# A change to a kernel

A Trainium2 kernel in Tile for eight cores. Each change is traced through the code before it is run; then its result is given, and at the end why.

## The inputs

From the reference program:

~~~python
kernel_name = 'mk_seq_preln_d2_jaxref_r8_7c849b'
~~~

The reference program's inputs, by name, type and shape, before any split over the cores:

~~~text
L0_attn_x: bfloat16 [2, 1024, 512]
L0_attn_Wq: bfloat16 [512, 512]
L0_attn_Wk: bfloat16 [512, 128]
L0_attn_Wv: bfloat16 [512, 128]
L0_attn_Wo: bfloat16 [512, 512]
L0_ffn_kernel: bfloat16 [512, 512]
L0_ffn_bias: bfloat16 [512]
L1_attn_qkv_w: bfloat16 [12288, 512]
L1_attn_out_w: bfloat16 [512, 4096]
L1_attn_gate_w: bfloat16 [4096, 512]
L1_attn_norm_w: bfloat16 [4096]
L1_ffn_W: bfloat16 [512, 512]
L1_ffn_b: bfloat16 [512]
L1_ffn_A: bfloat16 [64, 512]
L1_ffn_B: bfloat16 [512, 64]
L1_ffn_gate_w: bfloat16 [4, 512]
L1_ffn_gate_b: bfloat16 [4]
~~~

## The kernel

This version passes the check below. Parts that the changes do not touch are left out, as marked.

~~~python
import numpy as np
import ml_dtypes
# ... lines 3 to 8 stand in the diff
AX = mybir.AxisListType
G8 = [list(range(8))]
ALLC = ("core_a", "core_b", "hbm")
def input_shard_spec():
    return {
        "L0_attn_Wq": (None, ALLC),
        "L0_attn_Wk": (None, ALLC),
        "L0_attn_Wv": (None, ALLC),
        "L1_attn_qkv_w": (ALLC, None),
        "L1_attn_gate_w": (ALLC, None),
        "L1_attn_out_w": (None, ALLC),
        "L1_attn_norm_w": (ALLC,),
# ... lines 21 to 23 left out
def _tables():
# ... lines 25 to 28 left out
    rope = np.stack(
        [np.concatenate([cos16, sin16], 0), np.concatenate([cos16, cos16], 0), np.concatenate([sin16, sin16], 0)], 1
    )
    rope = np.tile(rope, (4, 1, 1))
# ... lines 33 to 44 left out
    tri = (diff >= 0).astype(np.float64)
    return (
# ... lines 47 to 49 left out
        _bf(np.concatenate([np.eye(128), tri], 1)),
    )
def kernel(tc, ins, outs):
    nc = tc.nc
    out = outs[0]
    rope_np, dec_np, sm_np, id_np = _tables()
    rope_d = nc.inline_tensor(rope_np, name="rope_tab")
    dec_d = nc.inline_tensor(dec_np, name="decay_tab")
    sm_d = nc.inline_tensor(sm_np, name="decay_small")
    id_d = nc.inline_tensor(id_np, name="ident_tri")
    x_d = ins["L0_attn_x"]
    pid = nc.sync.partition_id()
    import contextlib
# ... lines 63 to 69 stand in the diff
        def mm(shape=(128, 512), dt=F32, tag="mm"):
            return ps.tile(list(shape), dt, name=tag, tag=tag, bufs=PSB[tag])
        def r4(shape, name):
            return rp.tile(list(shape), BF, name=name, tag="r4")
        def load(name, shape, src, eng=nc.sync, dt=BF):
            t = cst.tile(shape, dt, name=name)
            eng.dma_start(out=t[:], in_=src)
            return t
        es.enter_context(
            tc.manual_schedule(
                engines={
                    mybir.EngineType.PE,
                    mybir.EngineType.Activation,
                    mybir.EngineType.DVE,
                    mybir.EngineType.Pool,
                    mybir.EngineType.SP,
                }
# ... lines 87 to 128 stand in the diff
        dsm = cst.tile([128, 8], F32, name="dsm")
# ... lines 130 to 138 stand in the diff
        nc.sync.dma_start(out=ag_n[0:64, :], in_=ins["L1_ffn_A"][:, :])
        nc.sync.dma_start(out=ag_n[64:68, :], in_=ins["L1_ffn_gate_w"][:, :])
        lb_n = load("lb_n", [128, 4, 64], ins["L1_ffn_B"].rearrange("(o p) r -> p o r", p=128))
        bias1 = load("bias1", [1, 512], ins["L1_ffn_b"].rearrange("(o n) -> o n", o=1))
        gb = load("gb", [1, 4], ins["L1_ffn_gate_b"].rearrange("(o n) -> o n", o=1))
# ... lines 144 to 222 stand in the diff
                    nc.tensor.matmul(
                        pvv[:, b, :], lhsT=xT[:, k, 128 * b : 128 * b + 128], rhs=wv[:, k, :], start=(k == 0), stop=(k == 3)
                    )
# ... lines 226 to 235 stand in the diff
                    for j in range(4):
                        nc.tensor.matmul(
                            po[:, q, j, :],
                            lhsT=pt[:, j, 128 * q : 128 * q + 128],
                            rhs=VA[bt, hk][:, ck, 0:17],
                            start=(c == 0 and q == 0 and j == 0),
                            stop=(c == nch - 1 and q == 3 and j == 3),
                            skip_group_check=True,
                        )
            prev = None
            for c in range(nch):
                hk, ck = divmod(c, 4)
                off = max(0, 128 * c - 512 * h)
                pt = r4([128, 4, 512], "a_pt")
                for j in range(4):
                    sp = mm(tag="s")
                    nc.tensor.matmul(
                        sp[:, off:512],
                        lhsT=KT[bt, hk][32 * j : 32 * j + 32, 128 * ck : 128 * ck + 128],
                        rhs=qt[32 * j : 32 * j + 32, off:512],
                        start=True,
                        stop=True,
                        tile_position=(32 * j, 0),
                    )
                    nc.scalar.activation(pt[:, j, off:512], sp[:, off:512], ACT.Exp, scale=0.25)
                    if j == 3 and hk == h:
                        nc.gpsimd.tensor_tensor(
                            out=pt[:, :, off : off + 128],
                            in0=pt[:, :, off : off + 128],
                            in1=tri.unsqueeze(1).to_broadcast([128, 4, 128]),
                            op=ALU.mult,
# ... lines 267 to 272 stand in the diff
            yield
            rc = wk2.tile([128, 4, 4], F32, name="a_rc")
            nc.vector.reciprocal(out=rc[:], in_=po[:, :, :, 16])
            ao = wk2.tile([128, 4, 4, 16], BF, name="a_ao", bufs=1)
# ... lines 277 to 282 stand in the diff
                    rec[:],
                    ao[:].rearrange("p b j d -> p b (j d)"),
                    remote_sem=cc.sems[0],
                    rearrange="R (S a) b c -> S (b a) R c",
                )
                cc.wait_inc(cc.sems[0], inc, acquire=[rec[:]])
            REC[bt, h] = rec
            yield
        x2t = {bt: cst.tile([128, 512], F32, name=f"x2_{bt}") for bt in range(2)}
        lb = cst.tile([64, 512], BF, name="lb")
        def norm_bf(src, sl, name, res, eps=1e-5):
            st = wk2.tile([128, 6], F32, name=name + "_st")
            mv = wk2.tile([128, 2], F32, name=name + "_mv")
            nc.vector.bn_stats(out=st[sl, :], in_=src)
            nc.vector.bn_aggr(out=mv[sl, :], in_=st[sl, :])
            r = rstd_of(mv[sl, 1:2], eps, sl, 1)
            yield
            y = wk2.tile([128, 512], BF, name=name + "_y", bufs=1)
            nc.vector.tensor_scalar(
                out=y[sl, :], in0=src, scalar1=mv[sl, 0:1], scalar2=r[sl, 0:1], op0=ALU.subtract, op1=ALU.mult
            )
            res.append(y)
        def stage_b(bt, h):
            rec = REC[bt, h]
            sl = slice(64 * h, 64 * h + 64)
            pt = mm((128, 4, 64), BF)
# ... lines 309 to 320 left out
            def tr(y, name):
                pt = mm((128, 4, 64), BF)
                for k in range(4):
                    nc.tensor.transpose(pt[:, k, :], y[sl, 128 * k : 128 * k + 128], ident[sl, sl])
                yT = wk2.tile([128, 4, 64], BF, name=name, bufs=1)
                nc.vector.tensor_copy(out=yT[:], in_=pt[:])
                return yT
            res = []
# ... lines 329 to 333 left out
            nc.tensor.matmul(p2[sl, :], lhsT=ones[0:1, 0:64], rhs=bias0[0:1, :], start=True, stop=False)
            for k in range(4):
                nc.tensor.matmul(p2[sl, :], lhsT=y1T[:, k, :], rhs=wf[:, k, :], start=False, stop=(k == 3))
            x2 = x2t[bt]
            nc.vector.tensor_tensor(out=x2[sl, :], in0=p2[sl, :], in1=x1[sl, :], op=ALU.add)
            yield from norm_bf(x2[sl, :], sl, "b2", res)
            yield
            hS = tr(res[1], "b_hS")
            hT = r4([128, 8, 4, 4, 16], "b_hR")
            hv = hT[:].rearrange("p r k b a -> p r (k b a)")
            with tc.collective(replica_groups=G8, shared_outs=[hv], sems=1) as cc:
                inc = cc.remote_dma_broadcast_einops(
                    hv, hS[:].rearrange("p k t -> p (k t)"), remote_sem=cc.sems[0], repeat="R p f -> S p R f"
                )
                cc.wait_inc(cc.sems[0], inc, acquire=[hv])
# ... lines 349 to 369 stand in the diff
        def prep_out():
            owT_l = r4([128, 4, 512], "wtmp")
            nws = cst.tile([128, 4], F32, name="nws")
            nc.vector.tensor_scalar(out=nws[:], in0=nw[:], scalar1=0.5, scalar2=None, op0=ALU.mult)
            for j in range(4):
                pt = mm((128, 4, 128), BF)
                for o in range(4):
                    nc.tensor.transpose(pt[:, o, :], ow_n[:, o, 128 * j : 128 * j + 128], ident)
                nc.vector.tensor_scalar(
                    out=owT_l[:, j, :],
                    in0=pt[:].rearrange("p o c -> p (o c)"),
                    scalar1=nws[:, j : j + 1],
                    scalar2=None,
# ... lines 383 to 395 stand in the diff
                for k in range(4):
                    nc.tensor.transpose(pt[:, k, :], w1_n[:, o, 128 * k : 128 * k + 128], ident)
                nc.vector.tensor_copy(out=w1T[:, :, 128 * o : 128 * o + 128], in_=pt[:])
                yield
            pt = mm((128, 4, 68), BF)
            for k in range(4):
                nc.tensor.transpose(pt[:, k, :], ag_n[:, 128 * k : 128 * k + 128], ident[0:68, 0:68])
            nc.vector.tensor_copy(out=agT[:], in_=pt[:])
            yield
            pt = mm((64, 4, 128), BF)
            for o in range(4):
# ... lines 407 to 413 stand in the diff
            bt, h, c = n // 8, (n // 4) % 2, n % 4
            hC = HC[bt, h][:, c].rearrange("p k r a -> p k (r a)")
            T = {}
# ... lines 417 to 431 stand in the diff
                if name == "vn":
                    for k in range(4):
                        nc.tensor.matmul(
                            sp[:], lhsT=hC[:, k], rhs=wT[:, k, 2].rearrange("p j d -> p (j d)"), start=(k == 0), stop=(k == 3)
                        )
                else:
                    w = {"qT": wT[:, :, 0], "kT": wT[:, :, 1], "tg": gT[:]}[name]
                    for j in range(4):
                        for k in range(4):
                            nc.tensor.matmul(
                                sp[:, 128 * j : 128 * j + 128], lhsT=w[:, k, j, :], rhs=hC[:, k], start=(k == 0), stop=(k == 3)
                            )
                act(name, sp)
            first = h == 0 and c == 0
            last = h == 1 and c == 3
            def chain():
# ... lines 448 to 462 left out
                if not last:
                    pt = mm((128, 4, 128), BF, tag="ch")
# ... lines 465 to 472 left out
                po = mm((128, 4, 128), tag="ch")
# ... lines 474 to 504 left out
                if c == 3:
                    gb_ = gbuf[bt][:, h]
                    sr = ssr[bt][64 * h : 64 * h + 64, :].unsqueeze(2)
                    with tc.collective(replica_groups=G8, shared_outs=[gb_, sr], sems=1) as cc:
                        i1 = cc.remote_dma_broadcast_einops(
                            sr, sss[:], remote_sem=cc.sems[0], rearrange="R (S a) b c -> S (b a) R c"
                        )
                        i2 = cc.remote_dma_broadcast_einops(
                            gb_,
                            gs[:].rearrange("p s j b a -> p s (j b a)"),
                            remote_sem=cc.sems[0],
                            rearrange="R p S f -> S p R f",
                        )
# ... lines 518 to 600 stand in the diff
            for _ in range(n):
                if next(g, "end") == "end":
                    return False
            return True
# ... lines 605 to 648 stand in the diff
            for i, name in enumerate(("vn", "kT", "qT", "tg")):
                if n < 16:
                    unit(name)
# ... lines 652 to 664 stand in the diff
~~~

## The check

Each version is built for the chip and then run in the instruction-level simulator with its race detector on. The run must end, and the outputs must be finite and agree with the reference within bounds. A version can fail by a data race, a semaphore race, a deadlock, NaN or inf, wrong values, a read of memory that it has not written, or a refusal by the build. The simulator fills memory that was never written with NaN and refuses most reads of bytes that still belong to an earlier tile. Tile gives a tile its slot at its first write; tiles of one tag take their slots in the order in which the code first writes them, while other ready work may be reordered; a deadlock over slots is found when the kernel is built.

## Change 1, to the kernel above

~~~diff
--- before.py
+++ after.py
@@ -3,6 +3,8 @@
 from concourse import mybir
 import concourse.bass as bass
 F32 = mybir.dt.float32
+I32 = mybir.dt.int32
+ET = mybir.EngineType
 BF = mybir.dt.bfloat16
 ACT = mybir.ActivationFunctionType
 ALU = mybir.AluOpType
@@ -63,7 +65,7 @@
     with contextlib.ExitStack() as es:
         cst = es.enter_context(tc.sbuf_pool(name="cst", bufs=1))
         wk2 = es.enter_context(tc.sbuf_pool(name="wk2", bufs=2))
-        rp = es.enter_context(tc.sbuf_pool(name="rp", bufs=14))
+        rp = es.enter_context(tc.sbuf_pool(name="rp", bufs=13))
         wk3 = es.enter_context(tc.sbuf_pool(name="wk3", bufs=4))
         ps = es.enter_context(tc.psum_pool(name="ps", bufs=1))
         PSB = {"s": 2, "acc": 1, "qk": 2, "ch": 2, "mm": 1}
@@ -87,42 +89,49 @@
             )
         )
         xt = {}
-        def load_x(bt, h):
+        def load_x(bt, h, parts=1):
             t = r4([128, 4, 512], "x_in")
-            nc.sync.dma_start(out=t[:], in_=x_d[bt, 512 * h : 512 * h + 512, :].rearrange("(b p) d -> p b d", p=128))
+            w = 4 // parts
+            for i in range(parts):
+                lo = 512 * h + 128 * w * i
+                nc.sync.dma_start(
+                    out=t[:, w * i : w * i + w, :], in_=x_d[bt, lo : lo + 128 * w, :].rearrange("(b p) d -> p b d", p=128)
+                )
             xt[bt, h] = t
-        load_x(0, 0)
-        wq = load("wq", [128, 4, 64], ins["L0_attn_Wq"].rearrange("(k p) n -> p k n", p=128), nc.scalar)
-        wk = load("wk", [128, 4, 16], ins["L0_attn_Wk"].rearrange("(k p) n -> p k n", p=128), nc.scalar)
-        wv = load("wv", [128, 4, 16], ins["L0_attn_Wv"].rearrange("(k p) n -> p k n", p=128), nc.scalar)
-        idt = load("idt", [128, 256], id_d[:, :])
-        ident, tri = idt[:, 0:128], idt[:, 128:256]
-        rope = cst.tile([128, 2, 3, 512], BF, name="rope")
-        nc.sync.dma_start(out=rope[:, 0], in_=rope_d[:, :, 0:512])
-        load_x(0, 1)
-        nc.sync.dma_start(out=rope[:, 1], in_=rope_d[:, :, 512:1024])
-        wo = load("wo", [128, 4, 512], ins["L0_attn_Wo"].rearrange("(k p) n -> p k n", p=128))
-        xres = {bt: cst.tile([128, 512], BF, name=f"xres{bt}") for bt in range(2)}
-        def load_xres(bt):
-            for h in range(2):
-                for b in range(4):
-                    p = 64 * h + 16 * b
-                    v = x_d[bt, 512 * h + 128 * b : 512 * h + 128 * b + 128, :].rearrange("(s a) d -> s a d", s=8)
-                    nc.sync.dma_start(
-                        out=xres[bt][p : p + 16, :], in_=v[bass.ds(pid, 1), :, :].rearrange("s a d -> (s a) d")
-                    )
-        load_xres(0)
-        wf = load("wf", [128, 4, 512], ins["L0_ffn_kernel"].rearrange("(k p) n -> p k n", p=128))
-        bias0 = load("bias0", [1, 512], ins["L0_ffn_bias"].rearrange("(o n) -> o n", o=1))
         wn = []
-        for j in range(4):
+        def load_wn(j):
             t = r4([128, 4, 512], "wtmp")
             nc.sync.dma_start(
                 out=t[:, 0:3, :], in_=ins["L1_attn_qkv_w"][384 * j : 384 * j + 384, :].rearrange("(c p) d -> p c d", p=128)
             )
             nc.sync.dma_start(out=t[:, 3, :], in_=ins["L1_attn_gate_w"][128 * j : 128 * j + 128, :])
             wn.append(t)
+        load_x(0, 0, 4)
+        wq = load("wq", [128, 4, 64], ins["L0_attn_Wq"].rearrange("(k p) n -> p k n", p=128), nc.scalar)
+        wk = load("wk", [128, 4, 16], ins["L0_attn_Wk"].rearrange("(k p) n -> p k n", p=128), nc.scalar)
+        wv = load("wv", [128, 4, 16], ins["L0_attn_Wv"].rearrange("(k p) n -> p k n", p=128), nc.scalar)
+        idt = load("idt", [128, 256], id_d[:, :])
+        ident, tri = idt[:, 0:128], idt[:, 128:256]
+        load_wn(0)
+        rope = cst.tile([128, 2, 3, 512], BF, name="rope")
+        nc.sync.dma_start(out=rope[:, 0], in_=rope_d[:, :, 0:512])
+        load_x(0, 1)
+        nc.sync.dma_start(out=rope[:, 1], in_=rope_d[:, :, 512:1024])
+        load_wn(1)
+        wo = load("wo", [128, 4, 512], ins["L0_attn_Wo"].rearrange("(k p) n -> p k n", p=128))
+        xres = {bt: cst.tile([128, 512], BF, name=f"xres{bt}") for bt in range(2)}
+        def load_xres(bt):
+            v = x_d[bt].rearrange("(hb s a) d -> s hb a d", s=8, a=16)
+            nc.sync.dma_start(out=xres[bt][:], in_=v[bass.ds(pid, 1)].rearrange("s hb a d -> (s hb) a d"))
+        load_xres(0)
         load_x(1, 0)
+        load_wn(2)
+        wf = load("wf", [128, 4, 512], ins["L0_ffn_kernel"].rearrange("(k p) n -> p k n", p=128))
+        bias0 = load("bias0", [1, 512], ins["L0_ffn_bias"].rearrange("(o n) -> o n", o=1))
+        load_wn(3)
+        ow_n = r4([128, 4, 512], "wtmp")
+        nc.sync.dma_start(out=ow_n[:], in_=ins["L1_attn_out_w"].rearrange("(o p) c -> p o c", p=128))
+        nw = load("nw", [128, 4], ins["L1_attn_norm_w"].rearrange("(j p) -> p j", p=128))
         load_x(1, 1)
         dec = cst.tile([128, 2, 4, 128], BF, name="dec")
         nc.sync.dma_start(out=dec[:], in_=dec_d[bass.ds(pid, 1), :, :, :, :].rearrange("c p t j n -> (c p) t j n"))
@@ -130,9 +139,6 @@
         nc.sync.dma_start(out=dsm[:], in_=sm_d[bass.ds(pid, 1), :, :].rearrange("c p j -> (c p) j"))
         dmask, qdec, kdec, bdec = dec[:, 0], dec[:, 1], dsm[:, 0:4], dsm[:, 4:8]
         load_xres(1)
-        ow_n = r4([128, 4, 512], "wtmp")
-        nc.sync.dma_start(out=ow_n[:], in_=ins["L1_attn_out_w"].rearrange("(o p) c -> p o c", p=128))
-        nw = load("nw", [128, 4], ins["L1_attn_norm_w"].rearrange("(j p) -> p j", p=128))
         w1_n = r4([128, 4, 512], "wtmp")
         nc.sync.dma_start(out=w1_n[:], in_=ins["L1_ffn_W"].rearrange("(o p) d -> p o d", p=128))
         ag_n = cst.tile([68, 512], BF, name="ag_n")
@@ -144,79 +150,119 @@
         mhalf = cst.tile([128, 4], F32, name="mhalf")
         nc.gpsimd.memset(mhalf[:], -0.5)
         ones = cst.tile([128, 128], BF, name="ones")
-        nc.gpsimd.memset(ones[:], 1.0)
+        nc.vector.memset(ones[:], 1.0)
+        bones = cst.tile([128, 4], BF, name="bones")
+        nc.vector.memset(bones[:], 0.0)
+        for j in range(4):
+            nc.vector.memset(bones[32 * j : 32 * j + 32, j : j + 1], 1.0)
         VA = {}
         for bt in range(2):
             for h in range(2):
                 VA[bt, h] = cst.tile([128, 4, 32], BF, name=f"va{bt}{h}")
-                nc.gpsimd.memset(VA[bt, h][:], 1.0)
-        wqp = cst.tile([128, 4, 4, 32], BF, name="wqp")
-        wq4 = wq[:].rearrange("p k (j d) -> p k j d", j=4)
+                nc.vector.memset(VA[bt, h][:], 1.0)
+        warm = r4([128, 512], "warm")
+        nc.vector.memset(warm[:], 0.0)
+        wqp = cst.tile([128, 16, 32], BF, name="wqp")
+        wq4 = wq[:].rearrange("p k (j d) -> p (k j) d", j=4)
         wkp = cst.tile([128, 2, 4, 8, 16], BF, name="wkp")
-        for k in range(4):
-            nc.vector.tensor_copy(out=wqp[:, k, :, 0:16], in_=wq4[:, k])
-            nc.vector.tensor_scalar(
-                out=wqp[:, k, :, 16:32:2], in0=wq4[:, k, :, 1::2], scalar1=-1.0, scalar2=None, op0=ALU.mult
-            )
-            nc.vector.tensor_copy(out=wqp[:, k, :, 17:32:2], in_=wq4[:, k, :, 0::2])
-        for k in range(4):
-            nc.vector.tensor_copy(out=wkp[:, 0, k], in_=wk[:, k, :].unsqueeze(1).to_broadcast([128, 8, 16]))
-            nc.vector.tensor_scalar(
-                out=wkp[:, 1, k, :, 0::2],
-                in0=wk[:, k, 1::2].unsqueeze(1).to_broadcast([128, 8, 8]),
-                scalar1=-1.0,
-                scalar2=None,
-                op0=ALU.mult,
-            )
-            nc.vector.tensor_copy(out=wkp[:, 1, k, :, 1::2], in_=wk[:, k, 0::2].unsqueeze(1).to_broadcast([128, 8, 8]))
+        nc.gpsimd.tensor_copy(out=wkp[:, 0], in_=wk[:].unsqueeze(2).to_broadcast([128, 4, 8, 16]))
+        nc.gpsimd.tensor_scalar(
+            out=wkp[:, 1, :, :, 0::2],
+            in0=wk[:, :, 1::2].unsqueeze(2).to_broadcast([128, 4, 8, 8]),
+            scalar1=-1.0,
+            scalar2=None,
+            op0=ALU.mult,
+        )
+        nc.gpsimd.tensor_copy(out=wkp[:, 1, :, :, 1::2], in_=wk[:, :, 0::2].unsqueeze(2).to_broadcast([128, 4, 8, 8]))
+        nc.gpsimd.tensor_copy(out=wqp[:, :, 0:16], in_=wq4)
+        nc.gpsimd.tensor_scalar(out=wqp[:, :, 16:32:2], in0=wq4[:, :, 1::2], scalar1=-1.0, scalar2=None, op0=ALU.mult)
+        nc.gpsimd.tensor_copy(out=wqp[:, :, 17:32:2], in_=wq4[:, :, 0::2])
         def rstd_of(mv, eps, sl, n):
             r = wk3.tile([128, 4], F32, name="rstd")
             nc.vector.tensor_scalar(out=r[sl, 0:n], in0=mv, scalar1=eps, scalar2=None, op0=ALU.add)
             nc.gpsimd.tensor_tensor(out=r[sl, 0:n], in0=r[sl, 0:n], in1=mhalf[sl, 0:n], op=ALU.pow)
             return r
-        KT, QT, REC, HC = {}, {}, {}, {}
-        def a_prep(bt, h):
+        def evict(eng, out, in_, scale=None):
+            if eng == "a":
+                nc.scalar.activation(out, in_, ACT.Copy, scale=1.0 if scale is None else scale)
+            elif scale is None:
+                nc.vector.tensor_copy(out=out, in_=in_)
+            else:
+                nc.vector.tensor_scalar(out=out, in0=in_, scalar1=scale, scalar2=None, op0=ALU.mult)
+        KT, QT, REC, HC, AO, KMX = {}, {}, {}, {}, {}, {}
+        def a_prep(bt, h, ev="vvvv"):
             x = xt[bt, h]
             st = wk2.tile([128, 4, 6], F32, name="a_st")
             mv = wk2.tile([128, 4, 2], F32, name="a_mv")
             for b in range(4):
                 nc.vector.bn_stats(out=st[:, b, :], in_=x[:, b, :])
                 nc.vector.bn_aggr(out=mv[:, b, :], in_=st[:, b, :])
-                yield
+                if b == 1:
+                    yield
             r = rstd_of(mv[:, :, 1], 1e-5, slice(0, 128), 4)
+            yield
+            xn = r4([128, 4, 512], "a_xn")
+            if "a" in ev:
+                nmr = wk2.tile([128, 4], F32, name="a_nmr")
+                nc.vector.scalar_tensor_tensor(
+                    out=nmr[:], in0=mv[:, :, 0], scalar=-1.0, in1=r[:, 0:4], op0=ALU.mult, op1=ALU.mult
+                )
+            for b in range(4):
+                if ev[b] == "a":
+                    nc.scalar.activation(
+                        xn[:, b, :], x[:, b, :], ACT.Identity, bias=nmr[:, b : b + 1], scale=r[:, b : b + 1]
+                    )
+                else:
+                    nc.vector.tensor_scalar(
+                        out=xn[:, b, :],
+                        in0=x[:, b, :],
+                        scalar1=mv[:, b, 0:1],
+                        scalar2=r[:, b : b + 1],
+                        op0=ALU.subtract,
+                        op1=ALU.mult,
+                    )
+                if b == 1:
+                    yield
             yield
             xT = r4([128, 4, 512], "a_xT")
             for b in range(4):
-                xn = wk2.tile([128, 512], BF, name="a_xn")
-                nc.vector.tensor_scalar(
-                    out=xn[:], in0=x[:, b, :], scalar1=mv[:, b, 0:1], scalar2=r[:, b : b + 1], op0=ALU.subtract, op1=ALU.mult
-                )
                 pt = mm((128, 4, 128), BF, tag="qk")
                 for k in range(4):
-                    nc.tensor.transpose(pt[:, k, :], xn[:, 128 * k : 128 * k + 128], ident)
-                nc.vector.tensor_copy(out=xT[:, :, 128 * b : 128 * b + 128], in_=pt[:])
+                    nc.tensor.transpose(pt[:, k, :], xn[:, b, 128 * k : 128 * k + 128], ident)
+                evict(ev[b], xT[:, :, 128 * b : 128 * b + 128], pt[:])
                 yield
             pk, pk2 = mm(tag="ch"), mm(tag="ch")
-            for dst, w in ((pk, wkp[:, 0]), (pk2, wkp[:, 1])):
+            kt = cst.tile([128, 512], BF, name=f"kt{bt}{h}")
+            t12 = wk2.tile([128, 1024], F32, name="a_t12", tag="a_t12", bufs=1)
+            t1, t2 = t12[:, 0:512], t12[:, 512:1024]
+            for i, dst in ((0, pk), (1, pk2)):
                 for k in range(4):
                     nc.tensor.matmul(
-                        dst[:], lhsT=w[:, k].rearrange("p a b -> p (a b)"), rhs=xT[:, k, :], start=(k == 0), stop=(k == 3)
+                        dst[:],
+                        lhsT=wkp[:, i, k].rearrange("p a b -> p (a b)"),
+                        rhs=xT[:, k, :],
+                        start=(k == 0),
+                        stop=(k == 3),
                     )
-            kt = cst.tile([128, 512], BF, name=f"kt{bt}{h}")
-            t1 = wk2.tile([128, 512], F32, name="a_t1", bufs=1)
-            t2 = wk2.tile([128, 512], F32, name="a_t2", bufs=1)
-            nc.vector.tensor_tensor(out=t1[:], in0=pk[:], in1=rope[:, h, 1], op=ALU.mult)
-            yield
+                    if k == 1:
+                        yield
+                nc.vector.tensor_tensor(out=(t1, t2)[i], in0=dst[:], in1=rope[:, h, 1 + i], op=ALU.mult)
+                yield
+            (nc.vector if (bt, h) == (0, 0) else nc.gpsimd).tensor_tensor(out=kt[:], in0=t1, in1=t2, op=ALU.add)
             pq = mm(tag="qk")
             for k in range(4):
                 nc.tensor.matmul(
-                    pq[:], lhsT=wqp[:, k].rearrange("p a b -> p (a b)"), rhs=xT[:, k, :], start=(k == 0), stop=(k == 3)
-                )
-            nc.vector.tensor_tensor(out=t2[:], in0=pk2[:], in1=rope[:, h, 2], op=ALU.mult)
-            nc.gpsimd.tensor_tensor(out=kt[:], in0=t1[:], in1=t2[:], op=ALU.add)
-            yield
-            qt = wk3.tile([128, 512], BF, name="a_qt")
+                    pq[:],
+                    lhsT=wqp[:, 4 * k : 4 * k + 4].rearrange("p a b -> p (a b)"),
+                    rhs=xT[:, k, :],
+                    start=(k == 0),
+                    stop=(k == 3),
+                )
+                if k == 1:
+                    yield
+            qt = cst.tile([128, 512], BF, name=f"qt{bt}{h}")
             nc.vector.tensor_tensor(out=qt[:], in0=pq[:], in1=rope[:, h, 0], op=ALU.mult)
+            yield
             pvv = mm((128, 4, 16), tag="qk")
             for b in range(4):
                 for k in range(4):
@@ -226,10 +272,102 @@
             nc.vector.tensor_copy(out=VA[bt, h][:, :, 0:16], in_=pvv[:])
             KT[bt, h], QT[bt, h] = kt, qt
             yield
+        LIMIT = 60.0
+        def a_flag(bt, h):
+            sqq = wk2.tile([128, 512], BF, name="a_sqq", bufs=1)
+            sqk = wk2.tile([32, 512], BF, name="a_sqk", bufs=1)
+            nc.gpsimd.tensor_tensor(out=sqk[:], in0=KT[bt, h][0:32, :], in1=KT[bt, h][0:32, :], op=ALU.mult)
+            nc.gpsimd.tensor_tensor(out=sqq[:], in0=QT[bt, h][:], in1=QT[bt, h][:], op=ALU.mult)
+            yield
+            pn = mm((128, 20), tag="mm")
+            for b in range(4):
+                nc.tensor.matmul(
+                    pn[:, 4 * b : 4 * b + 4], lhsT=sqq[:, 128 * b : 128 * b + 128], rhs=bones[:], start=True, stop=True
+                )
+                nc.tensor.matmul(
+                    pn[:, 16 + b : 17 + b], lhsT=sqk[:, 128 * b : 128 * b + 128], rhs=ones[0:32, 0:1], start=True, stop=True
+                )
+            mc = wk2.tile([128, 2], BF, name="a_mc")
+            nc.vector.tensor_reduce(out=mc[:, 0:1], in_=pn[:, 0:16], axis=AX.X, op=ALU.max)
+            nc.vector.tensor_reduce(out=mc[:, 1:2], in_=pn[:, 16:20], axis=AX.X, op=ALU.max)
+            yield
+            pf = mm((1, 2, 128), tag="mm")
+            for i in range(2):
+                nc.tensor.matmul(pf[:, i, :], lhsT=mc[:, i : i + 1], rhs=ident, start=True, stop=True)
+            kq = cst.tile([1, 2], F32, name=f"kq{bt}{h}")
+            nc.vector.tensor_reduce(out=kq[:], in_=pf[:], axis=AX.X, op=ALU.max)
+            if h == 1:
+                nc.vector.tensor_tensor(out=kq[:, 1:2], in0=kq[:, 1:2], in1=KMX[bt, 0][:, 1:2], op=ALU.max)
+            KMX[bt, h] = kq
+            fl = wk2.tile([1, 1], F32, name="a_fl")
+            fi = cst.tile([1, 1], I32, name=f"fi{bt}{h}")
+            nc.vector.tensor_tensor(out=fl[:], in0=kq[:, 0:1], in1=kq[:, 1:2], op=ALU.mult)
+            nc.vector.tensor_scalar(out=fi[:], in0=fl[:], scalar1=2.0 * (4.0 * LIMIT) ** 2, scalar2=None, op0=ALU.is_gt)
+            KMX[bt, h, "f"] = fi
+            yield
+        def a_exact(bt, h, ao):
+            pt = mm((128, 4, 128), BF, tag="qk")
+            po = mm((128, 17), tag="mm")
+            sp = mm(tag="s")
+            spare = gbuf[1][:].rearrange("p h r f -> p (h r f)")
+            sn = spare[:, 0:2048].bitcast(F32)
+            pb = spare[:, 2048:3072].rearrange("p (b k) -> p b k", b=8)
+            pbt = spare[:, 3072:4096].rearrange("p (b k) -> p b k", b=8)
+            mx = wk2.tile([128, 2], F32, name="x_mx", bufs=1)
+            rc = wk2.tile([128, 1], F32, name="x_rc", bufs=1)
+            nc.tensor.transpose(pt[:, 0, :], tri, ident)
+            neg = wk2.tile([128, 128], F32, name="x_neg", bufs=1)
+            nc.vector.tensor_scalar(out=neg[:], in0=pt[:, 0, :], scalar1=1e30, scalar2=-1e30, op0=ALU.mult, op1=ALU.add)
+            for q in range(4):
+                nb = 4 * h + q + 1
+                for j in range(4):
+                    js = slice(32 * j, 32 * j + 32)
+                    for hk in range(h + 1):
+                        n = min(nb - 4 * hk, 4)
+                        nc.tensor.matmul(
+                            sp[:, 0 : 128 * n],
+                            lhsT=QT[bt, h][js, 128 * q : 128 * q + 128],
+                            rhs=KT[bt, hk][js, 0 : 128 * n],
+                            start=True,
+                            stop=True,
+                            tile_position=(32 * j, 0),
+                        )
+                        full = n - 1 if hk == h else n
+                        if full:
+                            nc.vector.tensor_copy(out=sn[:, 512 * hk : 512 * hk + 128 * full], in_=sp[:, 0 : 128 * full])
+                        if hk == h:
+                            nc.vector.tensor_tensor(
+                                out=sn[:, 512 * hk + 128 * full : 512 * hk + 128 * n],
+                                in0=sp[:, 128 * full : 128 * n],
+                                in1=neg[:],
+                                op=ALU.add,
+                            )
+                    nc.vector.tensor_reduce(out=mx[:, 0:1], in_=sn[:, 0 : 128 * nb], axis=AX.X, op=ALU.max)
+                    nc.vector.tensor_scalar(out=mx[:, 1:2], in0=mx[:, 0:1], scalar1=-0.25, scalar2=None, op0=ALU.mult)
+                    nc.scalar.activation(
+                        pb[:, 0:nb, :].rearrange("p b k -> p (b k)"), sn[:, 0 : 128 * nb], ACT.Exp, bias=mx[:, 1:2], scale=0.25
+                    )
+                    for b0 in range(0, nb, 4):
+                        n = min(nb - b0, 4)
+                        for b in range(n):
+                            nc.tensor.transpose(pt[:, b, :], pb[:, b0 + b, :], ident)
+                        nc.vector.tensor_copy(out=pbt[:, b0 : b0 + n, :], in_=pt[:, 0:n, :])
+                    for b in range(nb):
+                        nc.tensor.matmul(
+                            po[:],
+                            lhsT=pbt[:, b, :],
+                            rhs=VA[bt, b // 4][:, b % 4, 0:17],
+                            start=(b == 0),
+                            stop=(b == nb - 1),
+                        )
+                    nc.vector.reciprocal(out=rc[:], in_=po[:, 16:17])
+                    nc.vector.tensor_scalar(out=ao[:, q, j, :], in0=po[:, 0:16], scalar1=rc[:], scalar2=None, op0=ALU.mult)
+        gbuf = {bt: cst.tile([128, 2, 8, 256], BF, name=f"gbuf{bt}") for bt in range(2)}
         def a_attn(bt, h):
             qt = QT[bt, h]
             po = mm((128, 4, 4, 17), tag="acc")
             nch = 4 * h + 4
+            flag = a_flag(bt, h)
             def pv(c, pt):
                 hk, ck = divmod(c, 4)
                 for q in range(max(0, c - 4 * h), 4):
@@ -267,6 +405,8 @@
                         )
                     if j == 2 and prev is not None:
                         pv(c - 1, prev)
+                    if j == 3 and c < 3:
+                        next(flag)
                     yield
                 prev = pt
             pv(nch - 1, prev)
@@ -277,6 +417,11 @@
             nc.vector.tensor_tensor(
                 out=ao[:], in0=po[:, :, :, 0:16], in1=rc[:].unsqueeze(3).to_broadcast([128, 4, 4, 16]), op=ALU.mult
             )
+            unsafe = nc.values_load(
+                KMX[bt, h, "f"][0:1, 0:1], engines=[ET.PE, ET.Activation, ET.DVE], min_val=0, max_val=1
+            )
+            with tc.If(unsafe > 0):
+                a_exact(bt, h, ao)
             rec = wk2.tile([64, 8, 64], BF, name="a_rec")
             with tc.collective(replica_groups=G8, shared_outs=[rec[:]], sems=1) as cc:
                 inc = cc.remote_dma_broadcast_einops(
@@ -349,21 +494,20 @@
             yield
             yield
             hC = r4([128, 4, 4, 8, 16], "hC")
+            HC[bt, h] = hC
             for b in range(4):
                 nc.vector.tensor_copy(out=hC[:, b], in_=hT[:, :, :, b].rearrange("p r k a -> p k r a"))
                 if b % 2:
                     yield
-            HC[bt, h] = hC
         wT = cst.tile([128, 4, 3, 4, 128], BF, name="wT")
         gT = cst.tile([128, 4, 4, 128], BF, name="gT")
-        def prep_qkv():
-            for j in range(4):
-                for c in range(4):
-                    pt = mm((128, 4, 128), BF, tag="qk")
-                    for k in range(4):
-                        nc.tensor.transpose(pt[:, k, :], wn[j][:, c, 128 * k : 128 * k + 128], ident)
-                    nc.vector.tensor_copy(out=wT[:, :, c, j, :] if c < 3 else gT[:, :, j, :], in_=pt[:])
-                    yield
+        def prep_qkv(j, ev="vvvv", tag="mm"):
+            for c in range(4):
+                pt = mm((128, 4, 128), BF, tag=tag)
+                for k in range(4):
+                    nc.tensor.transpose(pt[:, k, :], wn[j][:, c, 128 * k : 128 * k + 128], ident)
+                evict(ev[c], wT[:, :, c, j, :] if c < 3 else gT[:, :, j, :], pt[:], 0.5)
+                yield
         owT = cst.tile([128, 8, 4, 512], BF, name="owT")
         w1T = cst.tile([128, 4, 512], BF, name="w1T")
         agT = cst.tile([128, 4, 68], BF, name="agT")
@@ -383,13 +527,14 @@
                     op0=ALU.mult,
                 )
                 yield
-            ov = owT[:].rearrange("p r j o -> p r (j o)")
-            with tc.collective(replica_groups=G8, shared_outs=[ov], sems=1) as cc:
-                inc = cc.remote_dma_broadcast_einops(
-                    ov, owT_l[:].rearrange("p j o -> p (j o)"), remote_sem=cc.sems[0], repeat="R p f -> S p R f"
-                )
-                cc.wait_inc(cc.sems[0], inc, acquire=[ov])
-            yield
+            for j in range(4):
+                ov = owT[:, :, j, :]
+                with tc.collective(replica_groups=G8, shared_outs=[ov], sems=1) as cc:
+                    inc = cc.remote_dma_broadcast_einops(
+                        ov, owT_l[:, j, :], remote_sem=cc.sems[0], repeat="R p f -> S p R f"
+                    )
+                    cc.wait_inc(cc.sems[0], inc, acquire=[ov])
+                yield
         def prep_ffn():
             for o in range(4):
                 pt = mm((128, 4, 128), BF)
@@ -407,7 +552,6 @@
                 nc.tensor.transpose(pt[:, o, :], lb_n[:, o, :], ident)
             nc.vector.tensor_copy(out=lb[:], in_=pt[:].rearrange("p o c -> p (o c)"))
             yield
-        gbuf = {bt: cst.tile([128, 2, 8, 256], BF, name=f"gbuf{bt}") for bt in range(2)}
         ssr = {bt: cst.tile([128, 8], F32, name=f"ssr{bt}") for bt in range(2)}
         kvst, GS, SSS = {}, {}, {}
         def chunk(n, tanh_silu):
@@ -417,15 +561,14 @@
             def act(name, sp):
                 t = wk2.tile([128, 512], BF, name="c_" + name)
                 if name == "tg":
-                    nc.scalar.activation(t[:], sp[:], ACT.Tanh, scale=0.5)
+                    nc.scalar.activation(t[:], sp[:], ACT.Tanh)
                     nc.gpsimd.tensor_scalar(out=t[:], in0=t[:], scalar1=1.0, scalar2=None, op0=ALU.add)
                 elif tanh_silu:
                     u = wk2.tile([128, 512], BF, name="c_u")
-                    nc.scalar.activation(u[:], sp[:], ACT.Tanh, scale=0.5)
-                    nc.vector.tensor_scalar(out=u[:], in0=u[:], scalar1=0.5, scalar2=0.5, op0=ALU.mult, op1=ALU.add)
-                    nc.vector.tensor_tensor(out=t[:], in0=u[:], in1=sp[:], op=ALU.mult)
+                    nc.scalar.activation(u[:], sp[:], ACT.Tanh)
+                    nc.vector.scalar_tensor_tensor(out=t[:], in0=u[:], scalar=1.0, in1=sp[:], op0=ALU.add, op1=ALU.mult)
                 else:
-                    nc.scalar.activation(t[:], sp[:], ACT.Silu)
+                    nc.scalar.activation(t[:], sp[:], ACT.Silu, scale=2.0)
                 T[name] = t
             def unit(name):
                 sp = mm(tag="qk")
@@ -518,83 +661,100 @@
                         cc.wait_inc(cc.sems[0], i1 + i2, acquire=[gb_, sr])
                 yield
             return unit, chain
-        def stage_d(bt):
+        def stage_d(bt, half=None):
+            sl = slice(0, 128) if half is None else slice(64 * half, 64 * half + 64)
+            rows = sl.stop - sl.start
+            ss = wk2.tile([128, 1], F32, name="d_ss")
+            nc.vector.tensor_reduce(out=ss[sl], in_=ssr[bt][sl, :], axis=AX.X, op=ALU.add)
+            nc.vector.tensor_scalar(out=ss[sl], in0=ss[sl], scalar1=1.0 / 4096, scalar2=1e-5, op0=ALU.mult, op1=ALU.add)
+            nc.gpsimd.tensor_tensor(out=ss[sl], in0=ss[sl], in1=mhalf[sl, 0:1], op=ALU.pow)
             po = mm(tag="acc")
-            n = 0
-            for R in range(8):
-                for j in range(4):
-                    for h in range(2):
-                        nc.tensor.matmul(
-                            po[64 * h : 64 * h + 64, :],
-                            lhsT=gbuf[bt][:, h, R, 64 * j : 64 * j + 64],
-                            rhs=owT[:, R, j, :],
-                            start=(n == 0),
-                            stop=(n == 31),
-                        )
-                    n += 1
-                if R % 2:
+            nn = 32 if half is None else 16
+            for n in range(nn):
+                for t in range(2):
+                    R, j = n // 4, n % 4
+                    if half is not None:
+                        R += 4 * t
+                    nc.tensor.matmul(
+                        po[64 * t : 64 * t + 64, :],
+                        lhsT=gbuf[bt][:, t if half is None else half, R, 64 * j : 64 * j + 64],
+                        rhs=owT[:, R, j, :],
+                        start=(n == 0),
+                        stop=(n == nn - 1),
+                    )
+                if n % 4 == 3:
                     yield
-            ss = wk2.tile([128, 1], F32, name="d_ss")
-            nc.vector.tensor_reduce(out=ss[:], in_=ssr[bt][:], axis=AX.X, op=ALU.add)
-            nc.vector.tensor_scalar(out=ss[:], in0=ss[:], scalar1=1.0 / 4096, scalar2=1e-5, op0=ALU.mult, op1=ALU.add)
-            nc.gpsimd.tensor_tensor(out=ss[:], in0=ss[:], in1=mhalf[:, 0:1], op=ALU.pow)
             x3 = wk2.tile([128, 512], F32, name="d_x3", bufs=1)
-            nc.vector.scalar_tensor_tensor(out=x3[:], in0=po[:], scalar=ss[:], in1=x2t[bt][:], op0=ALU.mult, op1=ALU.add)
+            if half is None:
+                nc.vector.scalar_tensor_tensor(
+                    out=x3[:], in0=po[:], scalar=ss[:], in1=x2t[bt][:], op0=ALU.mult, op1=ALU.add
+                )
+            else:
+                sc_ = wk2.tile([128, 1], F32, name="d_ss2")
+                other = slice(64 - 64 * half, 128 - 64 * half)
+                nc.vector.tensor_copy(out=sc_[other], in_=ss[sl])
+                nc.vector.scalar_tensor_tensor(
+                    out=x3[sl], in0=po[sl, :], scalar=ss[sl], in1=x2t[bt][sl, :], op0=ALU.mult, op1=ALU.add
+                )
+                nc.vector.scalar_tensor_tensor(
+                    out=x3[sl], in0=po[other, :], scalar=sc_[other], in1=x3[sl], op0=ALU.mult, op1=ALU.add
+                )
             res = []
-            yield from norm_bf(x3[:], slice(0, 128), "d", res)
+            yield from norm_bf(x3[sl, :], sl, "d", res)
             y = res[0]
             yield
             pt = mm((128, 4, 128), BF)
             for k in range(4):
-                nc.tensor.transpose(pt[:, k, :], y[:, 128 * k : 128 * k + 128], ident)
+                nc.tensor.transpose(pt[:, k, 0:rows], y[sl, 128 * k : 128 * k + 128], ident[sl, sl])
             yT = wk2.tile([128, 4, 128], BF, name="d_yT", bufs=1)
-            nc.vector.tensor_copy(out=yT[:], in_=pt[:])
+            nc.vector.tensor_copy(out=yT[:, :, 0:rows], in_=pt[:, :, 0:rows])
             yield
             pa = mm((128, 68), tag="s")
             for k in range(4):
-                nc.tensor.matmul(pa[:], lhsT=yT[:, k, :], rhs=agT[:, k, :], start=(k == 0), stop=False)
-            nc.tensor.matmul(pa[:, 64:68], lhsT=ones[0:1, :], rhs=gb[0:1, :], start=False, stop=True)
+                nc.tensor.matmul(pa[sl], lhsT=yT[:, k, 0:rows], rhs=agT[:, k, :], start=(k == 0), stop=False)
+            nc.tensor.matmul(pa[sl, 64:68], lhsT=ones[0:1, 0:rows], rhs=gb[0:1, :], start=False, stop=True)
             pw = mm(tag="acc")
-            nc.tensor.matmul(pw[:], lhsT=ones[0:1, :], rhs=bias1[0:1, :], start=True, stop=False)
+            nc.tensor.matmul(pw[sl], lhsT=ones[0:1, 0:rows], rhs=bias1[0:1, :], start=True, stop=False)
             for k in range(4):
-                nc.tensor.matmul(pw[:], lhsT=yT[:, k, :], rhs=w1T[:, k, :], start=False, stop=False)
+                nc.tensor.matmul(pw[sl], lhsT=yT[:, k, 0:rows], rhs=w1T[:, k, :], start=False, stop=False)
             yield
             sc = wk2.tile([128, 4], F32, name="d_sc")
-            nc.vector.tensor_copy(out=sc[:], in_=pa[:, 64:68])
+            nc.vector.tensor_copy(out=sc[sl], in_=pa[sl, 64:68])
             mx = wk2.tile([128, 2], F32, name="d_mx")
-            m01, m23 = mx[:, 0:1], mx[:, 1:2]
+            m01, m23 = mx[sl, 0:1], mx[sl, 1:2]
             c_ = wk2.tile([128, 4], F32, name="d_c")
-            nc.vector.tensor_tensor(out=mx[:], in0=sc[:, 0:4:2], in1=sc[:, 1:4:2], op=ALU.max)
+            nc.vector.tensor_tensor(out=mx[sl], in0=sc[sl, 0:4:2], in1=sc[sl, 1:4:2], op=ALU.max)
             m123 = wk2.tile([128, 1], F32, name="d_m123")
             m012 = wk2.tile([128, 1], F32, name="d_m012")
-            nc.vector.tensor_tensor(out=m123[:], in0=m23, in1=sc[:, 1:2], op=ALU.max)
-            nc.vector.tensor_tensor(out=m012[:], in0=m01, in1=sc[:, 2:3], op=ALU.max)
-            nc.vector.tensor_tensor(out=c_[:, 0:1], in0=m123[:], in1=sc[:, 0:1], op=ALU.is_gt)
-            nc.vector.tensor_tensor(out=c_[:, 1:2], in0=m23, in1=m01, op=ALU.is_gt)
-            nc.vector.tensor_tensor(out=c_[:, 2:3], in0=sc[:, 3:4], in1=m012[:], op=ALU.is_gt)
+            nc.vector.tensor_tensor(out=m123[sl], in0=m23, in1=sc[sl, 1:2], op=ALU.max)
+            nc.vector.tensor_tensor(out=m012[sl], in0=m01, in1=sc[sl, 2:3], op=ALU.max)
+            nc.vector.tensor_tensor(out=c_[sl, 0:1], in0=m123[sl], in1=sc[sl, 0:1], op=ALU.is_gt)
+            nc.vector.tensor_tensor(out=c_[sl, 1:2], in0=m23, in1=m01, op=ALU.is_gt)
+            nc.vector.tensor_tensor(out=c_[sl, 2:3], in0=sc[sl, 3:4], in1=m012[sl], op=ALU.is_gt)
             xa = wk2.tile([128, 64], BF, name="d_xa")
-            nc.vector.tensor_copy(out=xa[:, 0:8], in_=pa[:, 0:8])
+            nc.vector.tensor_copy(out=xa[sl, 0:8], in_=pa[sl, 0:8])
             for i, (lo, hi) in enumerate(((8, 16), (16, 32), (32, 64))):
                 nc.vector.tensor_scalar(
-                    out=xa[:, lo:hi], in0=pa[:, lo:hi], scalar1=c_[:, i : i + 1], scalar2=None, op0=ALU.mult
+                    out=xa[sl, lo:hi], in0=pa[sl, lo:hi], scalar1=c_[sl, i : i + 1], scalar2=None, op0=ALU.mult
                 )
             yield
             px = mm((64, 128), BF)
-            nc.tensor.transpose(px[:], xa[:], ident)
+            nc.tensor.transpose(px[:, 0:rows], xa[sl], ident[sl, sl])
             xaT = wk2.tile([64, 128], BF, name="d_xaT")
-            nc.vector.tensor_copy(out=xaT[:], in_=px[:])
-            yield
-            nc.tensor.matmul(pw[:], lhsT=xaT[:], rhs=lb[:], start=False, stop=True)
+            nc.vector.tensor_copy(out=xaT[:, 0:rows], in_=px[:, 0:rows])
+            yield
+            nc.tensor.matmul(pw[sl], lhsT=xaT[:, 0:rows], rhs=lb[:], start=False, stop=True)
             fin = wk2.tile([128, 512], BF, name="d_fin", bufs=1)
-            nc.vector.tensor_tensor(out=fin[:], in0=pw[:], in1=x3[:], op=ALU.add)
-            allf = gbuf[0][:].rearrange("p h r f -> p (h r f)").rearrange("p (r f) -> p r f", r=8)
+            nc.vector.tensor_tensor(out=fin[sl], in0=pw[sl], in1=x3[sl], op=ALU.add)
+            allf = gbuf[0][:].rearrange("p h r f -> p (h r f)").rearrange("p (r f) -> p r f", r=8)[sl]
             with tc.collective(replica_groups=G8, shared_outs=[allf], sems=1) as cc:
-                inc = cc.remote_dma_broadcast_einops(allf, fin[:], remote_sem=cc.sems[0], repeat="R p f -> S p R f")
+                inc = cc.remote_dma_broadcast_einops(allf, fin[sl], remote_sem=cc.sems[0], repeat="R p f -> S p R f")
                 cc.wait_inc(cc.sems[0], inc, acquire=[allf])
-            for hb in range(8):
-                nc.sync.dma_start(
+            for i in range(rows // 16):
+                hb = sl.start // 16 + i
+                (nc.sync if i % 2 == 0 or half is None else nc.scalar).dma_start(
                     out=out[bt, 128 * hb : 128 * hb + 128, :].rearrange("(r a) f -> a r f", a=16),
-                    in_=allf[16 * hb : 16 * hb + 16, :, :],
+                    in_=allf[16 * i : 16 * i + 16, :, :],
                 )
             yield
         def step(g, n=1):
@@ -605,44 +765,92 @@
         def drain(g):
             while step(g):
                 pass
-        def weave(main, *others):
-            while step(main):
-                for g, n in others:
-                    step(g, n)
         def seq(*fs):
             for f in fs:
                 yield from f()
-        drain(a_prep(0, 0))
+        def pause(n):
+            for _ in range(n):
+                yield
+        pwm = mm(tag="s")
+        for i in range(8):
+            nc.tensor.matmul(pwm[:], lhsT=warm[:, 0:128], rhs=warm[:], start=True, stop=True)
+        p00 = a_prep(0, 0, "vava")
+        q0 = prep_qkv(0, "aaaa")
+        step(p00, 2)
+        step(q0, 2)
+        step(p00, 2)
+        step(p00, 4)
         p01 = a_prep(0, 1)
-        weave(a_attn(0, 0), (p01, 1))
+        step(p01, 1)
+        step(p00, 1)
+        step(q0, 1)
+        drain(p00)
+        drain(q0)
+        step(p01, 1)
+        at00 = a_attn(0, 0)
+        for i in range(16):
+            step(at00)
+            if i >= 1:
+                step(p01)
         drain(p01)
         at01 = a_attn(0, 1)
-        preps = seq(prep_qkv, lambda: a_prep(1, 0), lambda: a_prep(1, 1))
-        step(at01, 4)
+        step(at00)
+        step(at01, 3)
+        drain(at00)
+        fill = seq(
+            lambda: prep_qkv(1),
+            lambda: prep_qkv(2),
+            lambda: a_prep(1, 0),
+            lambda: prep_qkv(3),
+            lambda: a_prep(1, 1),
+            prep_out,
+            prep_ffn,
+        )
+        for i in range(4):
+            step(at01)
+            step(fill)
         b00 = stage_b(0, 0)
-        weave(b00, (at01, 2), (preps, 2))
-        weave(at01, (preps, 1))
-        drain(preps)
-        at1 = seq(lambda: a_attn(1, 0), lambda: a_attn(1, 1))
-        lat = seq(lambda: stage_b(0, 1), lambda: stage_b(1, 0), prep_out, prep_ffn, lambda: stage_b(1, 1), lambda: stage_d(0))
-        lat_gate = {"b10": False}
+        live = True
+        for n in (1, 3, 1, 1, 3, 1):
+            step(b00)
+            for _ in range(n):
+                step(at01)
+                step(fill)
+        step(b00, 2)
+        while step(at01):
+            step(fill, 1)
+        step(fill, 2)
+        step(b00)
+        def attn1():
+            for h in range(2):
+                while (1, h) not in QT:
+                    step(fill)
+                yield from a_attn(1, h)
+        at1 = attn1()
         NT = 4
-        prev = None
-        at_live = True
-        emitted_lat = 0
-        def lat_ready():
+        lat = seq(
+            lambda: stage_b(0, 1),
+            lambda: stage_b(1, 0),
+            lambda: stage_b(1, 1),
+            lambda: pause(4),
+            lambda: stage_d(0),
+            lambda: pause(2),
+            lambda: stage_d(1, 0),
+        )
+        def lat_ready(n):
             if (0, 1) not in HC:
                 return True
-            if (1, 0) not in HC and (1, 0) not in REC:
+            if (1, 0) not in REC:
+                return False
+            if (1, 0) in HC and (1, 1) not in REC:
                 return False
             return True
-        lat_live = True
+        prev = None
         for n in range(17):
-            cur = None
             if n < 16:
                 bt, h = n // 8, (n // 4) % 2
                 while (bt, h) not in HC:
-                    if not lat_ready() or ((1, 1) not in REC and (bt, h) == (1, 1)):
+                    if not lat_ready(n):
                         step(at1)
                     step(lat)
                 unit, chain = chunk(n, n < NT)
@@ -652,13 +860,19 @@
                 if prev is not None:
                     step(prev)
                 if n < NT:
+                    step(fill, 1)
                     step(at1, 3)
                 if n == NT - 1 and i == 3:
+                    drain(fill)
                     drain(at1)
-                if lat_ready() and not (n >= 16):
+                if n == 0 and i == 0:
+                    step(b00)
+                elif n == 0 and i == 1:
+                    drain(b00)
+                elif lat_ready(n) and n < 16:
                     step(lat)
             if prev is not None:
                 drain(prev)
             prev = chain() if n < 16 else None
         drain(lat)
-        drain(stage_d(1))
+        drain(stage_d(1, 1))
~~~

### Trace

1. Hunks in order.
- Names `I32` and `ET`.
- Pool `rp` goes from 14 to 13 slots.
- Loads: `load_x(parts)`, `load_wn(j)`, a one-DMA `load_xres`; `ow_n` and `nw` move earlier.
- Setup: memsets move to DVE; new `bones` and `warm`; `wqp`/`wkp` are built on Pool.
- `evict`; `a_prep` with an r4 tile `a_xn`, `t12`, cst `qt`, and `pk`/`pk2` (tag `ch`) across yields.
- `a_flag` (tag `mm`) and `a_exact` (tags `qk`, `mm`, `s`, and `gbuf[1]` as scratch) under `tc.If`.
- `HC` is set before its copies; `prep_qkv(j)` scales by 0.5; `prep_out` has four collectives.
- Activations are rescaled; `stage_d(bt, half)` is new; the emission schedule is rewritten.

2. Slots of r4. First writes run x00, wn0, x01, wn1, x10, wn2, wn3, ow_n, x11, w1_n, warm: 11. Then `a_xn` and `a_xT` of (0,0) make 13. Does the 14th, `a_xn` of (0,1), wait for ever? It is written after x00's last read (the `xn` writes) and after `warm`'s eight matmuls, both emitted earlier, so slots return. During `at01`, wn1 to wn3, ow_n, w1_n, x10 and x11 are seven, plus two `a_pt`; `fill` frees wn1 and wn2 before `a_prep(1, 0)` takes two. With hT and hC the count is about 11. Closed.

3. Scaling. Every `prep_qkv` eviction uses 0.5, so sp = x/2. Then (tanh(sp)+1)·sp = x·sigmoid(x); the other arm is `ACT.Silu, scale=2.0`; the gate uses `ACT.Tanh` without 0.5. These agree with the old values.

4. `xres` load. p = 16·hb + a with hb = 4h + b gives 64h + 16b + a, the old row order. The source is [8,16,512] and the target [128,512]. Element counts and order agree; whether the builder accepts different ranks is not printed. No wrong placement follows.

5. `a_prep` yields: 1 in stats, 1 after `r`, 2 in xn, 4 in xT, 4 over `pk`/`pk2`, 1 in `pq`, 1 after `qt`, 1 at the end: 15. `p01` is stepped 1+1+15 by the end of the `at00` loop, so QT[0,1] exists for `at01`. `t12` has one buffer, but p00 is drained before p01 reaches its write.

6. `a_flag`. `next(flag)` is called for c = 0, 1, 2, matching three yields. `pn` and `pf` are each written and reduced inside one segment, so the single `mm` bank is not held across a yield. Repeated `start=True` in one bank clears bits and not data, as the Trainium skill's PSUM page states; nothing accumulates there. KMX[bt,0] is set at chunk 2 of h = 0, before h = 1 asks. `fi` is written before `values_load`.

7. `a_exact` uses only PE, Activation and DVE, the three engines loaded. Its `spare` is 4096 bf16: 2048 for `sn` (1024 fp32), 1024 for `pb`, 1024 for `pbt`. Each part is written before it is read. Does it collide with later remote writes of `gbuf[1]`? The collective names `gb_` in `shared_outs`, and the If precedes it in emission, so Tile's dependency covers it. The tag `s` tiles of `at01` are consumed inside their segments, and `po` (`acc`) of at00 is read in `drain(at00)` before at01's first `pv` at c = 1.

8. `stage_b` order. Nine steps of b00 come before the loop: 6, 2, 1. Visible yields are 6, and lines 309-320 and 329-333 hide the others. n = 0 needs HC[0,0]; the ninth step must be the segment writing hC b = 0 and 1. That needs S = 10 yields, with four hidden. One lies in the first `norm_bf`; three more are plausible but not visible. Chunk 0 reads only hC[:,0], and `step(b00)` at i = 0 plus the drain write b = 2 and 3 before chunk 2.

9. `lat` counts. n = 0 gives 2 steps, each later n gives 4. `REC[1,0]` is set at at1 step 18, in n = 1, so `lat_ready` does not block. With S = 10, stage_d(0) starts at step 3·10+4+1 = 35. By the end of n = 8 the count is 2+32 = 34, and chain 7 (gbuf[0], h = 1) is drained there. So stage_d(0) starts at n = 9, i = 0, after the collective is emitted. With S = 9 it would start in n = 8, before it; the placement of nine b00 steps and `pause(4)` fit 10.

10. stage_d(0) has 8+7 = 15 yields: steps 35 to 49. `pause(2)` takes 50 and 51, and stage_d(1,0) starts at 52. The end of n = 12, where chain 11 is drained, is 50. So half 0 of gbuf[1] and `ssr[1][0:64]` are written first. `stage_d(1, 1)` comes after everything. The `acc` bank: at1 is drained at n = 3, so no attention `po` is open.

11. Tag `ch`: fill has 33 steps done before the loop, 27 of them before a_prep(1,1), so that generator stands at 6. n = 0 brings it to 10 (`pk` consumed). At n = 1, i = 0, step 11 opens `pk2`; at i = 1 chain 0's second segment runs with one `ch` slot occupied; step 12 then frees it. Would the chain need two at once there? Lines 448-504 hide most uses; the printed `pt` and `po` are sequential in name. No printed line makes a cycle.

12. `stage_d` halves. For half 0, t = 0 sums R 0-3 into partitions 0-63 and t = 1 sums R 4-7 into 64-127. Each starts its own quadrants, so neither `start` clears the other. Half 1 swaps `sl` and `other`. `fin[sl]` goes to `allf` rows of the same half, and hb = 4·half + i addresses the right 128 output rows.

13. The operand question is `in0=po[other, :], scalar=sc_[other], in1=x3[sl]`. The SBUF inputs start at 64 and 0. The Trainium skill's VectorE page says the compiler back end compares SBUF start partitions, the pointer scalar included, for `scalar_tensor_tensor` and refuses a difference. That is a real risk if the build goes through that back end. The hang clause on the same page does not apply: it needs two SBUF tensor inputs, and `in0` is PSUM. The data are right: `sc_[other]` is written by the copy from `ss[sl]` just before.

14. Pool operands: `wk`, `wq4`, `wkp`, `wqp`, `sqq` and the others are all SBUF, so no Pool instruction touches PSUM. Space: r4 drops 4 KiB, the old wk2 `a_xn` drops 2 KiB, `a_qt` moves to an equal 4 KiB, and `sqq`, `sqk` and `x_neg` add about 2.5 KiB. No growth.

15. Weighing. No data fault is certain on the printed lines. The riskiest reads are stage_d(0)'s of gbuf[0], closed by `drain(prev)` at the end of n = 8 if S is 10. The largest remaining doubt is the mixed start partitions of step 13, a possible build refusal, followed by the hidden `ch` use. The forecast is that the version passes, with a refusal next in line.

Verdict before the run: it passes the check (chance of passing: 62 in 100).

### Result

The version passed the check.

## Why change 1 passed

A near version deadlocked:

~~~text
concourse.bass_interp.DeadlockException: Deadlock detected!
Tile x_sn_573 (needed by I-568, BassTileConditionalBlock from kernel.py::422) is waiting for a slot of tag 'r4' of pool 'rp' (bufs=13); only 8 of that tag's slots are held (by a_pt_542, wtmp_134, wtmp_144, wtmp_151, wtmp_154, wtmp_165, x_in_142, x_in_158), but this control-flow block can't start until as many are free as its body uses.
If the tiles on a line above must be live at the same time, raise bufs= for their tag or give some of them another tag.
[cut]
~~~

From that version to this one (the hunks that bear on the fault; 6 others are left out):

~~~diff
--- before.py
+++ after.py
@@ -307,16 +307,22 @@
             yield
         def a_exact(bt, h, ao):
-            pl = mm((128, 128), BF, tag="mm")
-            nc.tensor.transpose(pl[:], tri, ident)
+            pt = mm((128, 4, 128), BF, tag="qk")
+            po = mm((128, 17), tag="mm")
+            sp = mm(tag="s")
+            spare = gbuf[1][:].rearrange("p h r f -> p (h r f)")
+            sn = spare[:, 0:2048].bitcast(F32)
+            pb = spare[:, 2048:3072].rearrange("p (b k) -> p b k", b=8)
+            pbt = spare[:, 3072:4096].rearrange("p (b k) -> p b k", b=8)
+            mx = wk2.tile([128, 2], F32, name="x_mx", bufs=1)
+            rc = wk2.tile([128, 1], F32, name="x_rc", bufs=1)
+            nc.tensor.transpose(pt[:, 0, :], tri, ident)
             neg = wk2.tile([128, 128], F32, name="x_neg", bufs=1)
-            nc.vector.tensor_scalar(out=neg[:], in0=pl[:], scalar1=1e30, scalar2=-1e30, op0=ALU.mult, op1=ALU.add)
+            nc.vector.tensor_scalar(out=neg[:], in0=pt[:, 0, :], scalar1=1e30, scalar2=-1e30, op0=ALU.mult, op1=ALU.add)
             for q in range(4):
                 nb = 4 * h + q + 1
                 for j in range(4):
                     js = slice(32 * j, 32 * j + 32)
-                    sn = rp.tile([128, 1024], F32, name="x_sn", tag="r4")
                     for hk in range(h + 1):
                         n = min(nb - 4 * hk, 4)
-                        sp = mm(tag="s")
                         nc.tensor.matmul(
                             sp[:, 0 : 128 * n],
@@ -337,19 +343,14 @@
                                 op=ALU.add,
                             )
-                    mx = wk2.tile([128, 2], F32, name="x_mx", bufs=1)
                     nc.vector.tensor_reduce(out=mx[:, 0:1], in_=sn[:, 0 : 128 * nb], axis=AX.X, op=ALU.max)
                     nc.vector.tensor_scalar(out=mx[:, 1:2], in0=mx[:, 0:1], scalar1=-0.25, scalar2=None, op0=ALU.mult)
-                    pb = r4([128, 8, 128], "x_pb")
                     nc.scalar.activation(
                         pb[:, 0:nb, :].rearrange("p b k -> p (b k)"), sn[:, 0 : 128 * nb], ACT.Exp, bias=mx[:, 1:2], scale=0.25
                     )
-                    pbt = r4([128, 8, 128], "x_pbt")
                     for b0 in range(0, nb, 4):
                         n = min(nb - b0, 4)
-                        pt = mm((128, 4, 128), BF, tag="qk")
                         for b in range(n):
                             nc.tensor.transpose(pt[:, b, :], pb[:, b0 + b, :], ident)
                         nc.vector.tensor_copy(out=pbt[:, b0 : b0 + n, :], in_=pt[:, 0:n, :])
-                    po = mm((128, 17), tag="mm")
                     for b in range(nb):
                         nc.tensor.matmul(
~~~

The easiest place to break was the body of `with tc.If(unsafe > 0):`. The message gives the deciding rule: a control-flow block "can't start until as many are free as its body uses".

In the near version `a_exact` wrote `x_sn`, `x_pb` and `x_pbt` in tag `r4` inside the `q` and `j` loops, 3 tiles on each of 16 trips. The message lists 8 of 13 slots held, so 5 were free and still not enough. The number the body was charged is not printed.

The holders are one `a_pt`, five `wtmp` and two `x_in`. They are likely wn1 to wn3, `ow_n`, `w1_n` and the two x tiles of bt 1. Their readers (`prep_qkv`, `a_prep`, `prep_out`, `prep_ffn`) likely come after the block in emission, so waiting could not free them. The message prints no such pairing.

The passing version asks for no `r4` slot there. `spare = gbuf[1][:].rearrange("p h r f -> p (h r f)")` supplies 4096 bf16: 2048 for `sn`, 1024 each for `pb` and `pbt`. `gbuf[1]` is a `cst` tile that receives its real data only from bt 1 chunks, after every attention block. `pt`, `po` and `sp` are each opened once per block instead of per trip.

The trace in hindsight. The forecast was right. One count in step 2 is false: the 14th first write of `r4` is the first `a_pt` of `at00`, written at i = 0 of its loop, and `a_xn` of (0,1) follows at i = 1 as the 15th. The `a_pt` too comes after the last read of x00 and the matmuls on `warm`, so the conclusion holds. Step 7 came nearest to the deciding point: it showed that `spare` holds all three scratch arrays and is free at that time. It did not ask what the `tc.If` body demands from `r4`, and step 2 counted slots without that rule, so the real risk closed only in part. Steps 8 and 9 rested on left-out `stage_b` lines (four hidden yields, S = 10), step 11 on left-out `chain` lines. The result settles these for the simulator. In step 13 the mixed SBUF starts were accepted, while the Trainium skill's VectorE page says the compiler back end refuses them; behaviour on a chip was not run.

To carry over. When a conditional block is added, find the slots its body uses per tag, beyond those its tiles already hold, and compare with the slots free at its start, not with the pool's total. Scratch from an idle fixed tile avoids the demand if its real writers come later.
